# A change to a kernel

A Trainium2 kernel in raw Bass. Each change is traced through the code before it is run; then its result is given, and at the end why.

## The inputs

The reference program's inputs, by name, type and shape:

~~~text
x: float32 [16, 128, 128]
ctx_1024: float32 [16, 128, 128]
g_xattn: float32 [2]
g_ffn: float32 [2]
L0_xattn_w_q: float32 [128, 128]
L0_xattn_b_q: float32 [128]
L0_xattn_w_k: float32 [128, 128]
L0_xattn_b_k: float32 [128]
L0_xattn_w_v: float32 [128, 128]
L0_xattn_b_v: float32 [128]
L0_xattn_w_o: float32 [128, 128]
L0_xattn_b_o: float32 [128]
L0_ffn_gate_w: float32 [128, 64]
L0_ffn_shared_gate_w: float32 [128, 1]
L0_ffn_shared_gate_up_w: float32 [128, 512]
L0_ffn_shared_down_w: float32 [256, 128]
L0_ffn_expert_gate_up_w: float32 [64, 128, 128]
L0_ffn_expert_down_w: float32 [64, 64, 128]
L1_xattn_Wq: float32 [128, 128]
L1_xattn_bq: float32 [128]
L1_xattn_Wk: float32 [128, 128]
L1_xattn_bk: float32 [128]
L1_xattn_Wv: float32 [128, 128]
L1_xattn_bv: float32 [128]
L1_xattn_Wo: float32 [128, 128]
L1_xattn_bo: float32 [128]
L1_ffn_W: float32 [128, 128]
L1_ffn_b: float32 [128]
L1_ffn_V_r: float32 [128, 32]
L1_ffn_C: float32 [128, 32]
~~~

## The kernel

This version passes the check below. Parts that the changes do not touch are left out, as marked.

~~~python
from contextlib import ExitStack
import numpy as np
import concourse.bass as bass
from concourse import mybir
F32 = mybir.dt.float32
F16 = mybir.dt.float16
BF16 = mybir.dt.bfloat16
I32 = mybir.dt.int32
ALU = mybir.AluOpType
ACT = mybir.ActivationFunctionType
AXX = mybir.AxisListType.X
P = 128
NB = 16
D = 128
T = NB * P
HEADS, DH = 16, 8
G = 4
J = 4
SCALE = float(DH) ** -0.5
EXPERTS, TOPK, CAP = 64, 8, 64
# ... lines 21 to 23 left out
EG = 16
NG = EXPERTS // EG
DIG = 8
CH = NG * DIG
# ... lines 28 to 35 stand in the diff
    c[:, C_ID:C_ID + P] = np.eye(P)
# ... lines 37 to 50 stand in the diff
            return es.enter_context(nc.sbuf_tensor(name, shape, dt))
        def sem(name):
            return es.enter_context(nc.semaphore(name))
        bank = [es.enter_context(nc.psum_tensor(f"bank{i}", [P, 512], F32)) for i in range(8)]
        table = nc.dram_tensor("token_table", (T + 1, ROW), F32).ap()
# ... lines 56 to 75 stand in the diff
        negid_b = sb("negid_b", [P, P], BF16)
        tri_b = sb("tri_b", [P, P], BF16)
        ones_d = sb("ones_d", [P, G, 32])
        ident = CON[:, C_ID:C_ID + P]
# ... lines 80 to 87 stand in the diff
        KS = sb("KS", [P, 2, G, P], F16)
        VM = sb("VM", [P, 2, G, D])
        VM_p = VM[:, :, :, :].rearrange("p b g d -> p b (g d)")
        VM_blocks = [bass.AP(v.tensor, v.offset, [v.ap[0], [32, J], [D + DH, G], [1, DH]]) for v in (VM_p[:, 0, :], VM_p[:, 1, :])]
        NM = sb("NM", [P, G, J], BF16)
        E = STORE_B[:, :].rearrange("p (g n) -> p g n", g=G)
        RD = sb("RD", [P, D])
        CN = sb("CN", [P, 2, D])
        STATS = sb("STATS", [P, 2, 6])
        MV = sb("MV", [P, NB, 2])
        MV_now = sb("MV_now", [P, 2])
        RS3 = sb("RS3", [P, NB, 1])
        RS = RS3[:, :, 0]
        VE = sb("VE", [P, NB])
        NW = sb("NW", [P, 2, NB])
        TB = sb("TB", [P, NB, ROW])
        XNT = sb("XNT", [P, T])
        GW = sb("GW", [P, EXPERTS + 1])
        SGU = sb("SGU", [P, 2 * FS])
        SD = sb("SD", [P, 2, D])
        EGU = sb("EGU", [P, EXPERTS, 2 * FE])
        ED = sb("ED", [P, EXPERTS // 2, D])
        ROUTE = sb("ROUTE", [P, 4, NB, EXPERTS])
        LG = ROUTE[:, 0, :, :]
        LM = sb("LM", [P, NB, EXPERTS])
        MASK = sb("MASK", [P, NB, EXPERTS], BF16)
        POS = ROUTE[:, 1, :, :]
# ... lines 115 to 117 left out
        TOP = sb("TOP", [P, NB, 8])
        SUMS = sb("SUMS", [P, NB])
        SG = sb("SG", [P, NB])
        HOT = BIG[:, :].bitcast(F16).rearrange("p (w n e s) -> p w n e s", w=2, n=NB, s=DIG)
        GA = BIG[:, :].rearrange("p (c r) -> p c r", r=ROW)
# ... lines 123 to 135 left out
        HS = STORE_B[:, 1024:2048].rearrange("p (c n) -> p c n", c=2)
# ... lines 137 to 141 left out
        FWT = sb("FWT", [P, D])
        FVC = sb("FVC", [32, 2, D])
        zrow = sb("zrow", [1, ROW])
# ... lines 145 to 159 stand in the diff
        aggr_done, rs_step, rs_ready = sem("aggr_done"), sem("rs_step"), sem("rs_ready")
        zero_set, zero_st = sem("zero_set"), sem("zero_st")
        m_xn, m_tr, m_xt = sem("m_xn"), sem("m_tr"), sem("m_xt")
        m_lg, m_lgc, m_sub, m_exp, m_step, m_mask = (sem(n) for n in ("m_lg", "m_lgc", "m_sub", "m_exp", "m_step", "m_mask"))
        m_sg = sem("m_sg")
        m_pos, m_hot, m_ids, m_idx = sem("m_pos"), sem("m_hot"), sem("m_ids"), sem("m_idx")
        m_tab, m_tabw = sem("m_tab"), sem("m_tabw")
        g_in = [sem(f"g_in{g}") for g in range(NG)]
        g_tr, g_xt, g_up, g_tanh, g_h1, g_act, g_dn, g_yt, g_bk, g_ys, g_wd, g_own = (
            sem(n) for n in ("g_tr", "g_xt", "g_up", "g_tanh", "g_h1", "g_act", "g_dn", "g_yt", "g_bk", "g_ys", "g_wd", "g_own"))
        y_st = sem("y_st")
        h_mm, h_tanh, h_h1, h_act, h_dn, h_sh, h_x = (sem(n) for n in ("h_mm", "h_tanh", "h_h1", "h_act", "h_dn", "h_sh", "h_x"))
        p_in = [sem(f"p_in{i}") for i in range(4)]
        p_sum, p_x, p_st, p_mv = sem("p_sum"), sem("p_x"), sem("p_st"), sem("p_mv")
        f_w, f_wf, f_xn, f_tr, f_xt, f_mm, f_x = (sem(n) for n in ("f_w", "f_wf", "f_xn", "f_tr", "f_xt", "f_mm", "f_x"))
        f_st = [sem("f_st0"), sem("f_st1")]
        x_v = x.rearrange("(n p) d -> p n d", p=P)
        ctx_v = ctx.rearrange("(n p) d -> n p d", p=P)
# ... lines 178 to 180 left out
        def wait(eng, semaphore, value):
            if isinstance(value, int) and value <= 0:
                return
            eng.wait_ge(semaphore, value)
        def over_batches(eng, layer, step):
            def pair(i, last):
                for p in range(2):
                    step(i, p, NB * layer + 2 * i + p, last)
            pair(0, False)
            with eng.Fori(1, NB // 2 - 1) as i:
                pair(i, False)
            pair(NB // 2 - 1, True)
        block = es.enter_context(nc.Block())
# ... lines 194 to 200 stand in the diff
                b = i * 2 + p
                sp.dma_start(CXB[:, p, :], ctx_v[b, :, :]).then_inc(cx_in[p], 16)
            for p in range(2):
# ... lines 204 to 212 stand in the diff
            sp.dma_start(EGU[:, :, :], egu.rearrange("e h f -> h e f")).then_inc(ld_moe, 16)
            sp.dma_start(ED[:, :, :], edown.rearrange("(k u) i h -> (u i) k h", u=2)).then_inc(ld_moe, 16)
            sp.wait_ge(zero_set, 2)
            for n in range(4):
                sp.dma_start(parts_z[:, n * 4096:(n + 1) * 4096], ZERO).then_inc(zero_st, 16)
            sp.dma_start(table[0:1, :], zrow[:, :]).then_inc(zero_st, 16)
            with sp.Fori(1, NB // 2) as i:
                for p in range(2):
                    ctx_tile(i, p, i * 2 + p, False)
            sp.wait_ge(m_tab, 1)
            sp.dma_start(table[1:T + 1, :].rearrange("(n p) r -> p n r", p=P), TB[:, :, :]).then_inc(m_tabw, 16)
            for p in range(2):
                ctx_tile(0, p, NB + p, False)
            sp.wait_ge(y_st, 16 * CH)
            for n in range(NB):
                wait(sp, p_sum, n - 3)
                sp.dma_start(PART[:, n % 4, :], parts_v[n, :, :]).then_inc(p_in[n % 4], 16)
            with sp.Fori(1, NB // 2) as i:
                for p in range(2):
                    ctx_tile(i, p, i * 2 + (NB + p), False)
            for m in range(4):
                sp.wait_ge(f_x, m + 1)
                sp.dma_start(out_v[m], OT[:, m % 2, :, :]).then_inc(f_st[m % 2], 16)
            for s in f_st:
                sp.wait_ge(s, 32)
# ... lines 238 to 249 stand in the diff
            pool.memset(zrow[:, 0:D + EXPERTS], 0.0).then_inc(zero_set, 1)
            pool.wait_ge(zero_st, 80)
            pool.wait_ge(m_tabw, 16)
            for g in range(NG):
                pool.wait_ge(m_idx, 1)
                for s in range(DIG):
# ... lines 256 to 264 left out
                                            YS[:, c, :], None, bounds_check=T * TOPK - 1,
                                            oob_is_err=False).then_inc(y_st, 16)
# ... lines 267 to 308 stand in the diff
                                   start=True, stop=True)
                mm.then_inc(max_mm, 1)
            def scores(p, g, B):
                wait(pe, exp_done, B * 4 + (g - 1))
                t = bank[2 + g % 2]
                pe.matmul(t[:, :], KS[:, p, g, :], QM[:, p, g, :, :], start=True, stop=False)
                wait(pe, max_got, B * 4 + (g + 1))
                for j in range(J):
                    mm = pe.matmul(t[:, j * P:(j + 1) * P], NM[:, g, j:j + 1].to_broadcast([P, P]), negid_b[:, :],
                                   start=False, stop=(j == J - 1))
                mm.then_inc(score_mm, 1)
            def weighted(p, g, B):
                if g == 0:
                    wait(pe, ctx_done, B - 1)
                    wait(pe, v_done, B + 1)
                wait(pe, exp_done, B * 4 + (g + 1))
                acc = bank[5 + p]
                for j in range(J):
                    pe.matmul(acc[32 * j:32 * j + 32, 0:P], VM[:, p, g, 32 * j:32 * j + 32],
                              E[:, g, j * P:(j + 1) * P], start=(g == 0), stop=(g == G - 1), skip_group_check=True)
                for j in range(J):
                    mm = pe.matmul(acc[32 * j:32 * j + 32, P:2 * P], ones_d[:, g, :], E[:, g, j * P:(j + 1) * P],
                                   start=False, stop=(g == G - 1), skip_group_check=True)
                mm.then_inc(pv_mm, 1)
# ... lines 333 to 358 stand in the diff
                def step(i, p, B, last):
                    q = 1 - p
                    end = last and p == 1
                    first = isinstance(i, int) and i == 0 and p == 0
                    for g in range(G):
                        if g < 2:
                            max_pass(p, g + 2, B)
                        elif not end:
# ... lines 367 to 369 left out
                        elif not end:
                            scores(q, 0, B + 1)
                        if g > 0:
# ... lines 373 to 388 stand in the diff
                                o_project(layer, q, B - 1, x_done, B - 1)
                        if layer == 0 and first and g == 0:
                            pe.wait_ge(bias_set, 3)
                over_batches(pe, layer, step)
                weighted(1, G - 1, B0 + NB - 1)
                o_project(layer, 1, B0 + NB - 1, x_done, B0 + NB - 1)
            attention(0)
            for m in range(4):
                pe.wait_ge(m_xn, m + 1)
                pe.wait_ge(x_done, NB)
                for n in range(4):
                    mm = pe.transpose(bank[m][:, n * P:(n + 1) * P], TB[:, 4 * m + n, 0:D], ident)
                mm.then_inc(m_tr, 1)
            pe.wait_ge(ld_moe, 80)
            for m in range(4):
                pe.wait_ge(m_xt, m + 1)
                for n in range(4):
                    t = 4 * m + n
                    mm = pe.matmul(bank[4 + m][:, n * 65:(n + 1) * 65], XNT[:, t * P:(t + 1) * P], GW[:, :],
                                   start=True, stop=True)
                mm.then_inc(m_lg, 1)
# ... lines 410 to 418 left out
            def shared_down(m):
# ... lines 420 to 422 left out
                for n in range(4):
                    for c in range(2):
                        mm = pe.matmul(bank[4][:, n * P:(n + 1) * P], HS[:, c, n * P:(n + 1) * P], SD[:, c, :],
# ... lines 426 to 429 left out
            for h in range(2):
                pe.matmul(bank[6 + h][:, :], tri_b[:, :], MASK[:, 8 * h:8 * h + 8, :], start=True, stop=False)
                for t in range(8 * h + 7):
                    lo = max(8 * h, t + 1)
                    n = 8 * h + 8 - lo
                    mm = pe.matmul(bank[6 + h][:, (lo - 8 * h) * 64:512], ones_b[:, :],
# ... lines 436 to 438 left out
            for t in range(NB):
                pe.wait_ge(m_hot, t + 1)
                for g in range(NG):
                    mm = pe.matmul(bank[5][:, g * P:(g + 1) * P], HOT[:, 0, t, EG * g:EG * g + EG, :],
# ... lines 443 to 448 left out
            def expert_in(g):
                pe.wait_ge(g_in[g], 16 * DIG)
                for h in range(2):
# ... lines 452 to 455 left out
                    for s in range(4):
                        mm = pe.transpose(bank[h][:, s * P:(s + 1) * P], GA[:, g * DIG + 4 * h + s, 0:D], ident)
                    mm.then_inc(g_tr, 1)
            def expert_up(g):
# ... lines 460 to 462 left out
                for k in range(EG // 2):
                    for w in range(2):
                        for u in range(2):
                            e = 2 * k + u
                            mm = pe.matmul(bank[2 + w][64 * u:64 * u + 64, k * CAP:(k + 1) * CAP],
# ... lines 468 to 470 left out
            def expert_down(g):
# ... lines 472 to 477 left out
                for u in range(2):
                    o = bank[4 + u][:, :].rearrange("p (s k a) -> p s k a", s=DIG, k=EG // 2)
                    for k in range(EG // 2):
                        mm = pe.matmul(o[:, :, k, :], ED[64 * u:64 * u + 64, g * (EG // 2) + k, :],
# ... lines 482 to 484 left out
            def expert_back(g):
                pe.wait_ge(g_yt, g + 1)
                for h in range(2):
# ... lines 488 to 491 left out
                    for s in range(4):
                        mm = pe.transpose(bank[6 + h][:, s * P:(s + 1) * P],
                                          YT[:, 4 * h + s, :, :, :].rearrange("p k u a -> p (k u a)"), ident)
                    mm.then_inc(g_bk, 1)
# ... lines 496 to 503 left out
            for m in range(4):
# ... lines 505 to 507 left out
                pe.wait_ge(x_done, 2 * NB)
                for n in range(4):
                    mm = pe.transpose(bank[m % 2][:, n * P:(n + 1) * P], TB[:, 4 * m + n, 0:D], ident)
                mm.then_inc(f_tr, 1)
                pe.wait_ge(f_xt, m + 1)
                if m >= 2:
                    pe.wait_ge(f_x, m - 1)
                for n in range(4):
# ... lines 516 to 560 stand in the diff
                act.activation(E[:, g, :], bank[2 + g % 2][:, :], ACT.Exp, scale=SCALE).then_inc(exp_done, 1)
# ... lines 562 to 590 stand in the diff
                act.wait_ge(m_tr, m + 1)
                act.activation(XNT[:, m * 512:(m + 1) * 512], bank[m][:, :], ACT.Copy).then_inc(m_xt, 1)
            act.wait_ge(m_sub, 1)
            act.activation(LM[:, :, :], LM[:, :, :], ACT.Exp).then_inc(m_exp, 1)
            act.activation(SG[:, :], SG[:, :], ACT.Tanh, scale=0.5).then_inc(m_exp, 1)
            for m in range(4):
                for c in range(2):
# ... lines 598 to 600 left out
                    act.activation(TS_[:, c, :], bank[c][:, :], ACT.Tanh, scale=0.5).then_inc(h_tanh, 1)
            for g in range(NG):
                for h in range(2):
# ... lines 604 to 606 left out
                    act.activation(XG[:, g % 2, 4 * h:4 * h + 4, :], bank[h][:, :].rearrange("p (s n) -> p s n", s=4),
                                   ACT.Copy).then_inc(g_xt, 1)
# ... lines 609 to 611 left out
                act.activation(TG[:, :], bank[2][:, :], ACT.Tanh, scale=0.5).then_inc(g_tanh, 1)
# ... lines 613 to 615 left out
                for u in range(2):
                    act.activation(YT[:, :, :, u, :], bank[4 + u][:, :].rearrange("p (s k a) -> p s k a", s=DIG, a=DIG),
                                   ACT.Copy).then_inc(g_own, 1)
# ... lines 619 to 621 left out
            for m in range(4):
                act.wait_ge(f_tr, m + 1)
                act.activation(XNT[:, m * 512:(m + 1) * 512], bank[m % 2][:, :], ACT.Copy).then_inc(f_xt, 1)
        @block.vector
        def _(dve):
            steps_taken = [0]
            def rsqrt_of_variances(lo, hi):
                def link(ins):
                    steps_taken[0] += 1
                    ins.then_inc(rs_step, 1)
                    dve.wait_ge(rs_step, steps_taken[0])
                c = slice(lo, hi)
                link(dve.tensor_scalar(VE[:, c], MV[:, c, 1], EPS, None, ALU.add))
                link(dve.tensor_scalar(RS[:, c].bitcast(I32), VE[:, c].bitcast(I32), -0.5, RSQRT_SEED, ALU.mult, ALU.add))
                for n in range(3):
# ... lines 637 to 639 left out
                    ins = dve.scalar_tensor_tensor(out=RS[:, c], in0=NW[:, 1, c], scalar=1.5, in1=RS[:, c],
                                                   op0=ALU.add, op1=ALU.mult)
                    if n < 2:
                        link(ins)
                ins.then_inc(rs_ready, 1)
            def normalised(i, p, B):
                wait(dve, tr_mm, B - 1)
# ... lines 647 to 660 stand in the diff
                if n >= 2:
                    dve.wait_ge(mv_done, n - 1)
# ... lines 663 to 665 left out
                if n == 3:
# ... lines 667 to 669 left out
                    for p in range(2):
                        normalised(0, p, p)
# ... lines 672 to 677 stand in the diff
            def output_biases():
                dve.wait_ge(bias_mm, 1)
                dve.wait_ge(ld_b, 32)
                dve.tensor_tensor(WF[:, :], bank[6][:, 2 * D:3 * D], FWT[:, :], ALU.add).then_inc(bias_set, 1)
# ... lines 682 to 719 stand in the diff
                dve.reciprocal(RD[:, :], bank[5 + p][:, D:2 * D]).then_inc(recip_done, 1)
            def normalise_context(p, B):
                wait(dve, recip_done, B + 1)
                wait(dve, o_mm, B - 1)
                dve.tensor_tensor(CN[:, p, :], bank[5 + p][:, 0:D], RD[:, :], ALU.mult).then_inc(ctx_done, 1)
            def residual(layer, i, p, B):
                wait(dve, o_mm, B + 1)
                b = i * 2 + p
                dve.scalar_tensor_tensor(out=X[:, b, :], in0=bank[7][:, 0:D], scalar=TH[:, layer:layer + 1],
                                         in1=X[:, b, :], op0=ALU.mult, op1=ALU.add).then_inc(x_done, 1)
            def before_statistics(layer, B):
                wait(dve, x_done, B + 1)
                wait(dve, mv_done, B + (NB + NB * layer - 1))
            def before_mean_variance(layer, B):
                wait(dve, stat_done, B + (NB + NB * layer + 1))
                wait(dve, mv_done, B + (NB + NB * layer))
            def statistics(layer, i, p, B):
                dve.bn_stats(STATS[:, p, :], X[:, i * 2 + p, :]).then_inc(stat_done, 1)
            def mean_variance(layer, i, p, B):
                dve.bn_aggr(MV_now[:, :], STATS[:, p, :]).then_inc(aggr_done, 1)
            def keep_mean_variance(layer, i, p, B):
                wait(dve, aggr_done, B + 1)
                dve.tensor_copy(MV[:, i * 2 + p, :], MV_now[:, :]).then_inc(mv_done, 1)
            def attention(layer):
                B0 = NB * layer
# ... lines 745 to 801 stand in the diff
                dve.wait_ge(mv_done, NB * (2 * layer + 2))
            attention(0)
            rsqrt_of_variances(0, NB)
            dve.wait_ge(rs_ready, 3)
            for t in range(NB):
                ins = dve.tensor_scalar(TB[:, t, 0:D], X[:, t, :], MV[:, t, 0:1], RS[:, t:t + 1], ALU.subtract, ALU.mult)
                if t % 4 == 3:
                    ins.then_inc(m_xn, 1)
            step_n = [0]
            def link(ins):
                step_n[0] += 1
                ins.then_inc(m_step, 1)
# ... lines 814 to 820 left out
            for t in range(NB):
                ins = dve.max(TOP[:, t, :], LG[:, t, :])
            link(ins)
            for t in range(NB):
                ins = dve.match_replace(POS[:, t, :], TOP[:, t, :], LG[:, t, :], -3.0e38)
            dve.tensor_tensor(LM[:, :, :], LG[:, :, :], TOP[:, :, 0:1].to_broadcast([P, NB, EXPERTS]),
                              ALU.subtract).then_inc(m_sub, 1)
# ... lines 828 to 838 left out
            for h in range(2):
                ins = dve.tensor_copy(POS[:, 8 * h:8 * h + 8, :].rearrange("p n e -> p (n e)"), bank[6 + h][:, :])
# ... lines 841 to 918 left out
            for n in range(NB):
# ... lines 920 to 923 left out
                dve.scalar_tensor_tensor(out=X[:, n, :], in0=ysum[:, n % 2, :], scalar=TH[:, 2:3], in1=X[:, n, :],
                                         op0=ALU.mult, op1=ALU.add).then_inc(p_x, 1)
# ... lines 926 to 935 left out
            for t in range(NB):
                ins = dve.tensor_scalar(TB[:, t, 0:D], X[:, t, :], MV[:, t, 0:1], RS[:, t:t + 1], ALU.subtract, ALU.mult)
                if t % 4 == 3:
                    ins.then_inc(f_xn, 1)
            for m in range(4):
# ... lines 941 to 943 left out
                dve.scalar_tensor_tensor(out=OT[:, m % 2, :, :].rearrange("p n d -> p (n d)"), in0=bank[2 + m % 2][:, :],
                                         scalar=TH[:, 3:4], in1=X[:, 4 * m:4 * m + 4, :].rearrange("p n d -> p (n d)"),
                                         op0=ALU.mult, op1=ALU.add).then_inc(f_x, 1)
def kernel(x, ctx_1024, g_xattn, g_ffn, L0_xattn_w_q, L0_xattn_b_q, L0_xattn_w_k, L0_xattn_b_k, L0_xattn_w_v,
           L0_xattn_b_v, L0_xattn_w_o, L0_xattn_b_o, L0_ffn_gate_w, L0_ffn_shared_gate_w, L0_ffn_shared_gate_up_w,
           L0_ffn_shared_down_w, L0_ffn_expert_gate_up_w, L0_ffn_expert_down_w, L1_xattn_Wq, L1_xattn_bq,
           L1_xattn_Wk, L1_xattn_bk, L1_xattn_Wv, L1_xattn_bv, L1_xattn_Wo, L1_xattn_bo, L1_ffn_W, L1_ffn_b,
# ... lines 951 to 958 stand in the diff
              (a(L1_xattn_Wq).T, a(L1_xattn_Wk).T, a(L1_xattn_Wv).T, a(L1_xattn_Wo).T, a(L1_xattn_bq), a(L1_xattn_bk),
               a(L1_xattn_bv), a(L1_xattn_bo))]
    data = {
# ... lines 962 to 973 stand in the diff
        "sdown": a(L0_ffn_shared_down_w),
        "egu": a(L0_ffn_expert_gate_up_w),
        "edown": a(L0_ffn_expert_down_w),
# ... lines 977 to 982 left out
    for name, v in data.items():
        v = np.ascontiguousarray(v)
# ... lines 985 to 987 left out
    program(nc, out=out, **aps)
    r = run_bass_kernel_spmd(nc, [arrays], core_ids=[0])
    return r.results[0]["out_0"].reshape(NB, P, D)
~~~

## The check

Each version is built for the chip and then run in the instruction-level simulator with its race detector on. The run must end, and the outputs must be finite and agree with the reference within bounds. A version can fail by a data race, a semaphore race, a deadlock, NaN or inf, wrong values, a read of memory that it has not written, or a refusal by the build. The simulator fills memory that was never written with NaN and refuses most reads of bytes that still belong to an earlier tile.

## Change 1, to the kernel above

~~~diff
--- before.py
+++ after.py
@@ -28,8 +28,8 @@
 ROW = 256
 EPS = 1e-5
 RSQRT_SEED = float(0x5F3759DF)
-C_ID, C_TRI, C_QUAD, C_KLO, C_QLO, C_SPLIT, C_OWN, C_DIG, C_TOK, C_TOK8 = 0, 128, 256, 260, 261, 262, 265, 281, 289, 305
-NCONST = 321
+C_ID, C_TRI, C_QUAD, C_OWN, C_DIG, C_TOK, C_TOK8 = 0, 128, 256, 260, 276, 284, 300
+NCONST = 316
 def shape_constants():
     c = np.zeros((P, NCONST), np.float32)
     p = np.arange(P)
@@ -37,14 +37,12 @@
     c[:, C_TRI:C_TRI + P] = p[:, None] < p[None, :]
     for j in range(J):
         c[:, C_QUAD + j] = p // 32 == j
-    c[:, C_KLO] = (p % 32) // 8 >= 2
-    c[:, C_QLO] = (p // 8) % 2 == 1
     c[:, C_OWN:C_OWN + EG] = p[:, None] // DIG == np.arange(EG)[None, :]
     c[:, C_DIG:C_DIG + DIG] = np.arange(DIG)
     c[:, C_TOK:C_TOK + NB] = p[:, None] + P * np.arange(NB)[None, :] + 1
     c[:, C_TOK8:C_TOK8 + NB] = TOPK * (p[:, None] + P * np.arange(NB)[None, :])
     return c
-def program(nc, x, ctx, consts, wrep, wv, wo, brep, brow, bvcol, gates, gate_w, sgu, sdown, egu, edown,
+def program(nc, x, ctx, consts, wqkvo, bcol, brow, gates, gate_w, sgu, sdown, egu, edown,
             ffn_wt, ffn_vt, ffn_ct, out):
     with ExitStack() as es:
         def sb(name, shape, dt=F32):
@@ -56,20 +54,14 @@
         parts = nc.dram_tensor("expert_parts", (T * TOPK, D), F32).ap()
         X = sb("X", [P, NB, D])
         CON = sb("CON", [P, NCONST])
-        WREP = sb("WREP", [P, 2, 2, 512])
-        WV = sb("WV", [P, 2, D])
-        WO = sb("WO", [P, 2, D])
+        W = sb("W", [P, 2, 4, D])
+        BC = sb("BC", [P, 2, 3])
         NBO = 3 * D
-        NBR = 2 * 2 * 512 + NBO
         BIG = sb("BIG", [P, 8192])
         BR = BIG[:, 0:NBO]
         BR_rest = BIG[:, NBO:2 * NBO]
         BR_part = BIG[:, 2 * NBO:3 * NBO].bitcast(BF16).rearrange("p (k n) -> p k n", k=2)
-        BQK = sb("BQK", [P, 16])
-        BQ_rest = sb("BQ_rest", [P, 16])
-        BQ3 = sb("BQ3", [P, 3, 16], BF16)
-        B3 = sb("B3", [P, NBR], BF16)
-        BVC = sb("BVC", [P, 2])
+        B3 = sb("B3", [P, NBO], BF16)
         GT = sb("GT", [P, 4])
         TH = sb("TH", [P, 4])
         ones_b = sb("ones_b", [P, P], BF16)
@@ -80,8 +72,9 @@
         CXB = sb("CXB", [P, 2, D])
         XN = sb("XN", [P, 2, D])
         XC = sb("XC", [P, 2, 2 * D])
-        LO = sb("LO", [P, 2, 512], F16)
-        QS = sb("QS", [P, 1, 512], F16)
+        HL = sb("HL", [P, 2, 2, P], F16)
+        SEL = sb("SEL", [P, 2, 2, G, P], F16)
+        QS = sb("QS", [P, 512], F16)
         STORE_A = sb("STORE_A", [P, 2048])
         STORE_B = sb("STORE_B", [P, 2048])
         QM = STORE_A[:, :].bitcast(F16).rearrange("p (b g j q) -> p b g j q", b=2, g=G, j=J)
@@ -145,15 +138,15 @@
         OT = EGU[:, 0:8, :].rearrange("p (b n) d -> p b n d", b=2)
         ld_con, ld_w, ld_b, ld_moe, ld_ffn = (sem(n) for n in ("ld_con", "ld_w", "ld_b", "ld_moe", "ld_ffn"))
         ld_x = [sem(f"ld_x{m}") for m in range(4)]
-        ld_w0, ld_w1, ld_bqk, bqk_set, bqk_in = (sem(n) for n in ("ld_w0", "ld_w1", "ld_bqk", "bqk_set", "bqk_in"))
+        ld_w0, sel_zero, vm_zero, sel_set = sem("ld_w0"), sem("sel_zero"), sem("vm_zero"), sem("sel_set")
         cx_in = [sem("cx_in0"), sem("cx_in1")]
         const_set, dve_set, bias_mm, bias_set = sem("const_set"), sem("dve_set"), sem("bias_mm"), sem("bias_set")
         gates_done = sem("gates_done")
         max_mm, max_got, score_mm, exp_done, pv_mm = (sem(n) for n in ("max_mm", "max_got", "score_mm", "exp_done", "pv_mm"))
         xn_done, tr_mm, xc_done = sem("xn_done"), sem("tr_mm"), sem("xc_done")
-        q_mm, q_low, q_split = sem("q_mm"), sem("q_low"), sem("q_split")
-        q_masked, q_masked3 = sem("q_masked"), sem("q_masked3")
-        k_mm, k_low, k_split = sem("k_mm"), sem("k_low"), sem("k_split")
+        qk_mm, hi_done, split_done = sem("qk_mm"), sem("hi_done"), sem("split_done")
+        qs_mm, q_stacked, q_masked = sem("qs_mm"), sem("q_stacked"), sem("q_masked")
+        ks_mm, k_stacked = sem("ks_mm"), sem("k_stacked")
         v_mm, v_done = sem("v_mm"), sem("v_done")
         recip_done, ctx_done, o_mm, x_done, stat_done, mv_done = (
             sem(n) for n in ("recip_done", "ctx_done", "o_mm", "x_done", "stat_done", "mv_done"))
@@ -194,7 +187,6 @@
         @block.sync
         def _(sp):
             sp.dma_start(X[:, 0:4, :], x_v[:, 0:4, :]).then_inc(ld_x[0], 16)
-            sp.dma_start(BQK[:, :], brep.rearrange("(p c) -> p c", p=P)).then_inc(ld_bqk, 16)
             sp.dma_start(CON[:, :], consts).then_inc(ld_con, 16)
             def ctx_tile(i, p, B, last):
                 wait(sp, tr_mm, B - 1)
@@ -204,9 +196,9 @@
                 ctx_tile(0, p, p, False)
             for m in range(1, 4):
                 sp.dma_start(X[:, 4 * m:4 * m + 4, :], x_v[:, 4 * m:4 * m + 4, :]).then_inc(ld_x[m], 16)
-            sp.wait_ge(bqk_set, 2)
-            for k in range(3):
-                sp.dma_start(B3[32 * k:32 * k + 1, 0:2048], BQ3[:, k, :]).then_inc(bqk_in, 16)
+            sp.wait_ge(ld_w, 16)
+            sp.wait_ge(ld_ffn, 48)
+            sp.wait_ge(ld_b, 32)
             sp.dma_start(GW[:, :], gate_w).then_inc(ld_moe, 16)
             sp.dma_start(SGU[:, :], sgu).then_inc(ld_moe, 16)
             sp.dma_start(SD[:, :, :], sdown.rearrange("(c p) d -> p c d", p=P)).then_inc(ld_moe, 16)
@@ -238,12 +230,13 @@
         @block.gpsimd
         def _(pool):
             pool.memset(ones_b[:, :], 1.0).then_inc(const_set, 1)
-            pool.memset(B3[:, :], 0.0).then_inc(bqk_set, 1)
+            pool.memset(SEL[:, :, :, :, :], 0.0).then_inc(sel_zero, 1)
+            pool.memset(VM[:, :, :, :], 0.0).then_inc(vm_zero, 1)
             pool.memset(ones_d[:, :, :], 0.0).then_inc(const_set, 1)
             pool.wait_ge(const_set, 2)
             for g in range(G):
                 pool.memset(ones_d[:, g, g * DH:(g + 1) * DH], 1.0).then_inc(const_set, 1)
-            pool.memset(VM[:, :, :, :], 0.0).then_inc(const_set, 1)
+            pool.memset(B3[:, :], 0.0).then_inc(const_set, 1)
             pool.memset(zrow[:, :], float(T * TOPK)).then_inc(const_set, 1)
             pool.memset(ZERO, 0.0).then_inc(zero_set, 1)
             pool.wait_ge(const_set, 8)
@@ -267,42 +260,44 @@
         @block.tensor
         def _(pe):
             def output_biases():
-                pe.wait_ge(ld_w, 48)
+                pe.wait_ge(ld_w, 16)
                 pe.wait_ge(ld_ffn, 48)
                 for layer in range(2):
-                    pe.matmul(bank[6][:, layer * D:(layer + 1) * D], BVC[:, layer:layer + 1].to_broadcast([P, P]),
-                              WO[:, layer, :], start=True, stop=True)
+                    pe.matmul(bank[6][:, layer * D:(layer + 1) * D], BC[:, layer, 2:3].to_broadcast([P, P]),
+                              W[:, layer, 3, :], start=True, stop=True)
                 pe.matmul(bank[6][:, 2 * D:3 * D], FVC[:, 0, :], FVC[:, 1, :], start=True, stop=True).then_inc(bias_mm, 1)
             def transposes(layer, i, p, B):
                 wait(pe, xn_done, B + 1)
                 pe.wait_ge(cx_in[p], i * 16 + (NB // 2 * layer + 1) * 16)
-                wait(pe, v_done, B)
+                wait(pe, split_done, B)
+                wait(pe, x_done, B - 3)
                 pe.transpose(bank[7][:, 0:D], XN[:, p, :], ident)
                 pe.transpose(bank[7][:, D:2 * D], CXB[:, p, :], ident).then_inc(tr_mm, 1)
-            def project(layer, which, moving, last_out):
+            def v_project(layer, p, B):
+                pe.matmul(bank[7][:, 0:D], XC[:, p, D:2 * D], W[:, layer, 2, :], start=True, stop=True).then_inc(v_mm, 1)
+            def qk_project(layer, p, B):
+                wait(pe, xc_done, B + 1)
+                for which in range(2):
+                    mm = pe.matmul(bank[7][:, (1 + which) * D:(2 + which) * D], W[:, layer, which, :],
+                                   XC[:, p, which * D:(which + 1) * D], start=True, stop=True)
+                mm.then_inc(qk_mm, 1)
+            def stack(which, done):
                 for g in range(G):
-                    pe.matmul(bank[4][:, g * P:(g + 1) * P], WREP[:, layer, which, g * P:(g + 1) * P], moving,
-                              start=True, stop=False)
-                    off = (layer * 2 + which) * 512 + g * P
-                    mm = pe.matmul(bank[4][:, g * P:(g + 1) * P], B3[:, off:off + P], ones_b[:, :],
-                                   start=False, stop=True)
-                mm.then_inc(last_out, 1)
-            def q_project(layer, p, B):
-                wait(pe, xc_done, B + 1)
-                wait(pe, k_split, B)
-                project(layer, 0, XC[:, p, 0:D], q_mm)
-            def k_project(layer, p, B):
-                wait(pe, q_split, B + 1)
-                project(layer, 1, XC[:, p, D:2 * D], k_mm)
-            def v_project(layer, p, B):
-                wait(pe, xc_done, B + 1)
-                wait(pe, x_done, B - 2)
-                pe.matmul(bank[7][:, 0:D], XC[:, p, D:2 * D], WV[:, layer, :], start=True, stop=True).then_inc(v_mm, 1)
+                    for part in range(2):
+                        mm = pe.matmul(bank[4][:, g * P:(g + 1) * P], SEL[:, which, part, g, :], HL[:, which, part, :],
+                                       start=(part == 0), stop=(part == 1))
+                mm.then_inc(done, 1)
+            def q_stack(B):
+                wait(pe, split_done, B + 1)
+                wait(pe, k_stacked, B)
+                stack(0, qs_mm)
+            def k_stack(B):
+                wait(pe, q_stacked, B + 1)
+                stack(1, ks_mm)
             def max_pass(p, g, B):
                 if g == 0:
                     wait(pe, q_masked, B + 1)
-                    wait(pe, q_masked3, B + 1)
-                    wait(pe, k_split, B + 1)
+                    wait(pe, k_stacked, B + 1)
                 wait(pe, max_got, B * 4 + (g - 1))
                 for j in range(J):
                     mm = pe.matmul(bank[g % 2][:, j * P:(j + 1) * P], QM[:, p, g, j, :], KS[:, p, g, :],
@@ -333,26 +328,29 @@
             def o_project(layer, p, B, read, value):
                 wait(pe, ctx_done, B + 1)
                 wait(pe, read, value)
-                off = 2048 + layer * D
-                pe.matmul(bank[7][:, 0:D], CN[:, p, :], WO[:, layer, :], start=True, stop=False)
+                off = layer * D
+                pe.matmul(bank[7][:, 0:D], CN[:, p, :], W[:, layer, 3, :], start=True, stop=False)
                 pe.matmul(bank[7][:, 0:D], ones_b[:, :], B3[:, off:off + D], start=False, stop=True).then_inc(o_mm, 1)
             def attention(layer):
                 B0 = NB * layer
                 pe.wait_ge(ld_con, 16)
                 transposes(layer, 0, 0, B0)
                 if layer == 0:
-                    pe.wait_ge(ld_w0, 16)
-                    pe.wait_ge(bqk_in, 48)
-                    pe.wait_ge(const_set, 8)
+                    pe.wait_ge(ld_w0, 32)
                 else:
-                    pe.wait_ge(ld_w1, 16)
-                q_project(layer, 0, B0)
-                k_project(layer, 0, B0)
-                if layer == 0:
-                    output_biases()
+                    pe.wait_ge(ld_w, 16)
+                qk_project(layer, 0, B0)
                 v_project(layer, 0, B0)
                 transposes(layer, 0, 1, B0 + 1)
-                q_project(layer, 1, B0 + 1)
+                if layer == 0:
+                    pe.wait_ge(sel_set, 1)
+                q_stack(B0)
+                k_stack(B0)
+                qk_project(layer, 1, B0 + 1)
+                if layer == 0:
+                    pe.wait_ge(const_set, 8)
+                    output_biases()
+                q_stack(B0 + 1)
                 max_pass(0, 0, B0)
                 max_pass(0, 1, B0)
                 scores(0, 0, B0)
@@ -373,16 +371,21 @@
                             weighted(p, g - 1, B)
                         elif not first:
                             weighted(q, G - 1, B - 1)
+                        if g == 0 and not last:
+                            transposes(layer, i + 1, p, B + 2)
                         if g == 0 and not end:
-                            k_project(layer, q, B + 1)
+                            k_stack(B + 1)
+                        if g == 1 and not last:
+                            qk_project(layer, p, B + 2)
+                        if g == 1 and not end:
+                            if last:
+                                wait(pe, x_done, B - 1)
                             v_project(layer, q, B + 1)
-                        if g == 1 and not last:
-                            transposes(layer, i + 1, p, B + 2)
-                        if g == 2 and not last:
-                            q_project(layer, p, B + 2)
+                        if g == 3 and not last:
+                            q_stack(B + 2)
                         if g == 3 and not first:
                             if not last:
-                                o_project(layer, q, B - 1, xc_done, B + 3)
+                                o_project(layer, q, B - 1, split_done, B + 3)
                             elif p == 0:
                                 o_project(layer, q, B - 1, v_done, B + 2)
                             else:
@@ -516,45 +519,45 @@
                     t = 4 * m + n
                     pe.matmul(bank[2 + m % 2][:, n * P:(n + 1) * P], XNT[:, t * P:(t + 1) * P], WF[:, :],
                               start=True, stop=False)
-                    mm = pe.matmul(bank[2 + m % 2][:, n * P:(n + 1) * P], ones_b[:, :], B3[:, 2048 + 2 * D:NBR],
+                    mm = pe.matmul(bank[2 + m % 2][:, n * P:(n + 1) * P], ones_b[:, :], B3[:, 2 * D:NBO],
                                    start=False, stop=True)
                 mm.then_inc(f_mm, 1)
         @block.scalar
         def _(act):
-            act.dma_start(WREP[:, 0, :, :], wrep[:, 0, :, :]).then_inc(ld_w0, 16)
-            act.dma_start(WV[:, :, :], wv).then_inc(ld_w, 16)
-            act.dma_start(WO[:, :, :], wo).then_inc(ld_w, 16)
-            act.dma_start(BVC[:, :], bvcol).then_inc(ld_w, 16)
+            act.dma_start(W[:, 0, :, :], wqkvo[:, 0, :, :]).then_inc(ld_w0, 16)
+            act.dma_start(BC[:, :, :], bcol).then_inc(ld_w0, 16)
+            act.dma_start(W[:, 1, :, :], wqkvo[:, 1, :, :]).then_inc(ld_w, 16)
             act.dma_start(GT[:, :], gates.rearrange("(a n) -> a n", a=1).to_broadcast([P, 4])).then_inc(ld_b, 16)
             act.dma_start(BR[:, :], brow.rearrange("(a n) -> a n", a=1).to_broadcast([P, NBO])).then_inc(ld_b, 16)
             act.dma_start(FWT[:, :], ffn_wt).then_inc(ld_ffn, 16)
             act.dma_start(FVC[:, 0, :], ffn_vt).then_inc(ld_ffn, 16)
             act.dma_start(FVC[:, 1, :], ffn_ct).then_inc(ld_ffn, 16)
-            act.dma_start(WREP[:, 1, :, :], wrep[:, 1, :, :]).then_inc(ld_w1, 16)
             act.wait_ge(ld_b, 32)
             act.activation(TH[:, :], GT[:, :], ACT.Tanh).then_inc(gates_done, 1)
             def transposed(p, B):
                 wait(act, tr_mm, B + 1)
                 wait(act, v_mm, B - 1)
                 act.activation(XC[:, p, :], bank[7][:, 0:2 * D], ACT.Copy).then_inc(xc_done, 1)
-            def q_low_part(B):
-                wait(act, q_mm, B + 1)
-                wait(act, q_split, B)
-                act.activation(LO[:, 0, :], bank[4][:, :], ACT.Copy, scale=CON[:, C_QLO:C_QLO + 1]).then_inc(q_low, 1)
-            def k_low_part(B):
-                wait(act, k_mm, B + 1)
-                wait(act, k_split, B)
-                act.activation(LO[:, 1, :], bank[4][:, :], ACT.Copy, scale=CON[:, C_KLO:C_KLO + 1]).then_inc(k_low, 1)
-            def q_mask3(p, B):
-                wait(act, q_split, B + 1)
-                wait(act, score_mm, B * 4 - 4)
-                act.activation(QM[:, p, :, J - 1, :], QS[:, 0, :].rearrange("p (g q) -> p g q", g=G), ACT.Copy,
-                               scale=CON[:, C_QUAD + J - 1:C_QUAD + J]).then_inc(q_masked3, 1)
             def values(p, B):
                 wait(act, v_mm, B + 1)
                 wait(act, pv_mm, B * 4 - 4)
                 act.activation(VM_blocks[p], bank[7][:, 0:D].rearrange("p (j g d) -> p j g d", j=J, g=G),
                                ACT.Copy).then_inc(v_done, 1)
+            def high_parts(layer, B):
+                wait(act, qk_mm, B + 1)
+                wait(act, ks_mm, B)
+                act.activation(HL[:, 0, 0, :], bank[7][:, D:2 * D], ACT.Identity, bias=BC[:, layer, 0:1])
+                act.activation(HL[:, 1, 0, :], bank[7][:, 2 * D:3 * D], ACT.Identity,
+                               bias=BC[:, layer, 1:2]).then_inc(hi_done, 1)
+            def q_stack_out(B):
+                wait(act, qs_mm, B + 1)
+                wait(act, q_masked, B)
+                act.activation(QS[:, :], bank[4][:, :], ACT.Copy).then_inc(q_stacked, 1)
+            def k_stack_out(p, B):
+                wait(act, ks_mm, B + 1)
+                wait(act, score_mm, B * 4 - 4)
+                act.activation(KS[:, p, :, :].rearrange("p g k -> p (g k)"), bank[4][:, :],
+                               ACT.Copy).then_inc(k_stacked, 1)
             def exponentials(g, B):
                 wait(act, score_mm, B * 4 + (g + 1))
                 wait(act, pv_mm, B * 4 + (g - 3))
@@ -562,29 +565,34 @@
             def attention(layer):
                 B0 = NB * layer
                 transposed(0, B0)
-                q_low_part(B0)
-                k_low_part(B0)
-                q_mask3(0, B0)
+                if layer == 0:
+                    act.wait_ge(vm_zero, 1)
+                    act.wait_ge(ld_w0, 32)
                 values(0, B0)
+                high_parts(layer, B0)
                 transposed(1, B0 + 1)
-                q_low_part(B0 + 1)
+                q_stack_out(B0)
+                k_stack_out(0, B0)
+                high_parts(layer, B0 + 1)
                 exponentials(0, B0)
                 def step(i, p, B, last):
                     end = last and p == 1
                     q = 1 - p
                     for g in range(G):
+                        if g == 0 and not end:
+                            q_stack_out(B + 1)
                         if g < 3:
                             exponentials(g + 1, B)
                         elif not end:
                             exponentials(0, B + 1)
+                        if g == 0 and not last:
+                            transposed(p, B + 2)
                         if g == 0 and not end:
-                            q_mask3(q, B + 1)
-                            k_low_part(B + 1)
+                            k_stack_out(q, B + 1)
+                        if g == 1 and not end:
                             values(q, B + 1)
                         if g == 1 and not last:
-                            transposed(p, B + 2)
-                        if g == 2 and not last:
-                            q_low_part(B + 2)
+                            high_parts(layer, B + 2)
                 over_batches(act, layer, step)
             attention(0)
             for m in range(4):
@@ -647,14 +655,6 @@
                 b = i * 2 + p
                 dve.tensor_scalar(XN[:, p, :], X[:, b, :], MV[:, b, 0:1], RS3[:, b, :],
                                   ALU.subtract, ALU.mult).then_inc(xn_done, 1)
-            dve.wait_ge(ld_bqk, 16)
-            dve.tensor_copy(BQ3[:, 0, :], BQK[:, :]).then_inc(dve_set, 1)
-            dve.wait_ge(dve_set, 1)
-            dve.tensor_tensor(BQ_rest[:, :], BQK[:, :], BQ3[:, 0, :], ALU.subtract).then_inc(dve_set, 1)
-            dve.wait_ge(dve_set, 2)
-            dve.tensor_copy(BQ3[:, 1, :], BQ_rest[:, :]).then_inc(dve_set, 1)
-            dve.wait_ge(dve_set, 3)
-            dve.tensor_tensor(BQ3[:, 2, :], BQ_rest[:, :], BQ3[:, 1, :], ALU.subtract).then_inc(bqk_set, 1)
             for n in range(NB):
                 if n % 4 == 0:
                     dve.wait_ge(ld_x[n // 4], 16)
@@ -672,6 +672,15 @@
                     dve.wait_ge(ld_con, 16)
                     dve.tensor_scalar(negid_b[:, :], ident, -1.0, None, ALU.mult).then_inc(dve_set, 1)
                     dve.tensor_copy(tri_b[:, :], CON[:, C_TRI:C_TRI + P]).then_inc(dve_set, 1)
+                    dve.wait_ge(sel_zero, 1)
+                    rows = ident.rearrange("p (j g d) -> p j g d", j=J, g=G)
+                    for g in range(G):
+                        for part in range(2):
+                            for t in range(2):
+                                for which, term in ((0, 2 * t + part), (1, 2 * part + t)):
+                                    out_rows = SEL[:, which, part, g, :].rearrange("p (j t d) -> p j t d", j=J, t=4)
+                                    ins = dve.tensor_copy(out_rows[:, :, term, :], rows[:, :, g, :])
+                    ins.then_inc(sel_set, 1)
             dve.wait_ge(mv_done, NB)
             rsqrt_of_variances(4, NB)
             dve.wait_ge(rs_ready, 2)
@@ -682,38 +691,36 @@
                 dve.tensor_tensor(BR[:, 0:2 * D], bank[6][:, 0:2 * D], BR[:, 0:2 * D], ALU.add).then_inc(bias_set, 1)
                 dve.wait_ge(bias_set, 2)
                 dve.tensor_copy(BR_part[:, 0, :], BR[:, :]).then_inc(dve_set, 1)
+                dve.wait_ge(dve_set, 3)
+                dve.tensor_tensor(BR_rest[:, :], BR[:, :], BR_part[:, 0, :], ALU.subtract).then_inc(dve_set, 1)
+                dve.wait_ge(dve_set, 4)
+                dve.tensor_copy(BR_part[:, 1, :], BR_rest[:, :]).then_inc(dve_set, 1)
+                dve.wait_ge(dve_set, 5)
+                dve.tensor_tensor(BR[:, :], BR_rest[:, :], BR_part[:, 1, :], ALU.subtract).then_inc(dve_set, 1)
                 dve.wait_ge(dve_set, 6)
-                dve.tensor_tensor(BR_rest[:, :], BR[:, :], BR_part[:, 0, :], ALU.subtract).then_inc(dve_set, 1)
-                dve.wait_ge(dve_set, 7)
-                dve.tensor_copy(BR_part[:, 1, :], BR_rest[:, :]).then_inc(dve_set, 1)
-                dve.wait_ge(dve_set, 8)
-                dve.tensor_tensor(BR[:, :], BR_rest[:, :], BR_part[:, 1, :], ALU.subtract).then_inc(dve_set, 1)
-                dve.wait_ge(dve_set, 9)
-                dve.tensor_copy(B3[0:1, 2048:NBR], BR_part[0:1, 0, :])
-                dve.tensor_copy(B3[32:33, 2048:NBR], BR_part[32:33, 1, :])
-                dve.tensor_copy(B3[64:65, 2048:NBR], BR[64:65, :]).then_inc(bias_set, 1)
+                dve.wait_ge(const_set, 8)
+                dve.tensor_copy(B3[0:1, 0:NBO], BR_part[0:1, 0, :])
+                dve.tensor_copy(B3[32:33, 0:NBO], BR_part[32:33, 1, :])
+                dve.tensor_copy(B3[64:65, 0:NBO], BR[64:65, :]).then_inc(bias_set, 1)
             def maxima(g, B):
                 wait(dve, max_mm, B * 4 + (g + 1))
                 wait(dve, score_mm, B * 4 + (g - 3))
                 dve.tensor_reduce(NM[:, g, :], bank[g % 2][:, :].rearrange("p (j k) -> p j k", j=J), AXX,
                                   ALU.max).then_inc(max_got, 1)
-            def q_parts(B):
-                wait(dve, q_low, B + 1)
-                wait(dve, q_masked, B)
-                wait(dve, q_masked3, B)
-                dve.tensor_tensor(QS[:, 0, :], bank[4][:, :], LO[:, 0, :], ALU.subtract).then_inc(q_split, 1)
+            def low_parts(layer, B):
+                wait(dve, hi_done, B + 1)
+                for which in range(2):
+                    ins = dve.scalar_tensor_tensor(out=HL[:, which, 1, :], in0=bank[7][:, (1 + which) * D:(2 + which) * D],
+                                                   scalar=BC[:, layer, which:which + 1], in1=HL[:, which, 0, :],
+                                                   op0=ALU.add, op1=ALU.subtract)
+                ins.then_inc(split_done, 1)
             def q_mask(p, B):
-                wait(dve, q_split, B + 1)
+                wait(dve, q_stacked, B + 1)
                 wait(dve, score_mm, B * 4 - 4)
-                for j in range(J - 1):
-                    ins = dve.tensor_scalar(QM[:, p, :, j, :], QS[:, 0, :].rearrange("p (g q) -> p g q", g=G),
+                for j in range(J):
+                    ins = dve.tensor_scalar(QM[:, p, :, j, :], QS[:, :].rearrange("p (g q) -> p g q", g=G),
                                             CON[:, C_QUAD + j:C_QUAD + j + 1], None, ALU.mult)
                 ins.then_inc(q_masked, 1)
-            def k_parts(p, B):
-                wait(dve, k_low, B + 1)
-                wait(dve, score_mm, B * 4 - 4)
-                dve.tensor_tensor(KS[:, p, :, :].rearrange("p g k -> p (g k)"), bank[4][:, :], LO[:, 1, :],
-                                  ALU.subtract).then_inc(k_split, 1)
             def reciprocals(p, B):
                 wait(dve, pv_mm, B * 4 + 4)
                 wait(dve, ctx_done, B)
@@ -745,57 +752,55 @@
                 if layer > 0:
                     for p in range(2):
                         normalised(0, p, B0 + p)
-                q_parts(B0)
+                low_parts(layer, B0)
                 q_mask(0, B0)
-                k_parts(0, B0)
+                low_parts(layer, B0 + 1)
                 if layer == 0:
                     output_biases()
                 maxima(0, B0)
                 maxima(1, B0)
-                q_parts(B0 + 1)
                 def step(i, p, B, last):
                     q = 1 - p
                     end = last and p == 1
                     first = isinstance(i, int) and i == 0
                     one_back = i - 1 if p == 0 else i
+                    alone = first and p == 0
                     for g in range(G):
-                        if g == 0 and not first:
-                            residual(layer, i - 1, p, B - 2)
+                        if g == 0 and not last:
+                            normalised(i + 1, p, B + 2)
+                        if g == 3 and not alone:
+                            residual(layer, one_back, q, B - 1)
+                            before_statistics(layer, B - 1)
                         if g == 1 and not first:
-                            before_statistics(layer, B - 2)
+                            before_mean_variance(layer, B - 2)
                         if g < 2:
                             maxima(g + 2, B)
                         elif not end:
                             maxima(g - 2, B + 1)
                         if g == 0 and not end:
                             q_mask(q, B + 1)
-                        if g == 1:
-                            if not first:
-                                statistics(layer, i - 1, p, B - 2)
-                            if not end:
-                                k_parts(q, B + 1)
-                        if g == 2 and not (first and p == 0):
-                            if not first:
-                                before_mean_variance(layer, B - 2)
+                        if g == 1 and not first:
+                            mean_variance(layer, i - 1, p, B - 2)
+                        if g == 1 and not alone:
                             reciprocals(q, B - 1)
-                            if not first:
-                                mean_variance(layer, i - 1, p, B - 2)
+                        if g == 1 and not first:
+                            keep_mean_variance(layer, i - 1, p, B - 2)
+                        if g == 1 and not alone:
                             normalise_context(q, B - 1)
-                            if not first:
-                                keep_mean_variance(layer, i - 1, p, B - 2)
-                        if g == 0 and not last:
-                            normalised(i + 1, p, B + 2)
-                        if g == 3 and not last:
-                            q_parts(B + 2)
+                        if g == 2 and not last:
+                            low_parts(layer, B + 2)
+                        if g == 3 and not alone:
+                            statistics(layer, one_back, q, B - 1)
                 over_batches(dve, layer, step)
                 n = NB // 2 - 1
                 B1 = B0 + NB - 1
                 reciprocals(1, B1)
                 normalise_context(1, B1)
                 for p in range(2):
-                    residual(layer, n, p, B1 - 1 + p)
-                    before_statistics(layer, B1 - 1 + p)
-                    statistics(layer, n, p, B1 - 1 + p)
+                    if p == 1:
+                        residual(layer, n, p, B1 - 1 + p)
+                        before_statistics(layer, B1 - 1 + p)
+                        statistics(layer, n, p, B1 - 1 + p)
                     before_mean_variance(layer, B1 - 1 + p)
                     mean_variance(layer, n, p, B1 - 1 + p)
                     keep_mean_variance(layer, n, p, B1 - 1 + p)
@@ -951,8 +956,6 @@
            L1_ffn_V_r, L1_ffn_C):
     import concourse.bacc as bacc
     from concourse.bass_utils import run_bass_kernel_spmd
-    g, j, t, d = np.meshgrid(np.arange(G), np.arange(J), np.arange(4), np.arange(DH), indexing="ij")
-    cols = ((J * j + g) * DH + d + 0 * t).reshape(-1)
     a = np.asarray
     layers = [(a(L0_xattn_w_q), a(L0_xattn_w_k), a(L0_xattn_w_v), a(L0_xattn_w_o), a(L0_xattn_b_q), a(L0_xattn_b_k),
                a(L0_xattn_b_v), a(L0_xattn_b_o)),
@@ -962,12 +965,9 @@
         "x": a(x).reshape(T, D),
         "ctx": a(ctx_1024).reshape(T, D),
         "consts": shape_constants(),
-        "wrep": np.stack([np.stack([w[0][:, cols], w[1][:, cols]], 1) for w in layers], 1),
-        "wv": np.stack([w[2] for w in layers], 1),
-        "wo": np.stack([w[3] for w in layers], 1),
-        "brep": np.concatenate([w[k][cols] for w in layers for k in (4, 5)]),
+        "wqkvo": np.stack([np.stack(w[0:4], 1) for w in layers], 1),
+        "bcol": np.stack([np.stack(w[4:7], 1) for w in layers], 1),
         "brow": np.concatenate([layers[0][7], layers[1][7], a(L1_ffn_b)]),
-        "bvcol": np.stack([w[6] for w in layers], 1),
         "gates": np.concatenate([a(g_xattn), a(g_ffn)]),
         "gate_w": np.concatenate([a(L0_ffn_gate_w), a(L0_ffn_shared_gate_w)], 1),
         "sgu": a(L0_ffn_shared_gate_up_w),
~~~

### Trace

1. Hunks in order.
- Constants: C_KLO, C_QLO and C_SPLIT go; NCONST becomes 316.
- Buffers: `W` [P,2,4,D] and `BC` [P,2,3] replace WREP, WV, WO and BVC; `B3` shrinks to 384 columns; `HL`, `SEL` are new; `LO` goes; `QS` loses a dim.
- Semaphores: sel_zero, vm_zero, sel_set, qk_mm, hi_done, split_done, qs_mm, q_stacked, ks_mm, k_stacked replace the q_/k_ low and split set.
- sync: the BQ3 copies go; waits on ld_w, ld_ffn, ld_b come in. gpsimd: memsets of SEL and VM move; B3 counts in const_set.
- tensor: Q and K projections go to bank 7 columns 128:384, then selection matmuls fill bank 4. The loop order changes.
- vector: SEL copies, low_parts, all four masks, residual in the same step as its context.
- Host: wqkvo, bcol.

2. Constants. TRI 128, QUAD 256 to 259, OWN 260 to 275, DIG 276 to 283, TOK 284 to 299, TOK8 300 to 315. The total is 316, so no overlap.

3. Host layouts. `np.stack(w[0:4], 1)` is (D,4,D), stacked over layers (D,2,4,D), which is W. `bcol` is (D,2,3), which is BC. `W[:, layer, which, :]` as stationary gives outputs on partitions, so a per-partition bias is right; V keeps tokens on partitions.

4. Does SEL reproduce the old row order? The old column for (g,j,t,d) was (4j+g)*8+d. Now `rows[:, :, g, :]` picks ident column (4j+g)*8+d and lands at j*32+term*8+d. Q terms `2 * t + part` are hi,lo,hi,lo; K terms `2 * part + t` are hi,hi,lo,lo. The products are hi·hi, lo·hi, hi·lo, lo·lo: the full product. Each (which, part, g) block fills two of four terms; the rest come from the memset behind `dve.wait_ge(sel_zero, 1)`. The 32nd copy carries sel_set, and PE waits for it before q_stack(0).

5. Operand legality. `ACT.Identity` with `bias=BC[:, layer, 0:1]` reads PSUM and writes fp16 SBUF; the Trainium skill's ScalarE page puts identity in every table set. low_parts has one PSUM tensor input, one SBUF tensor and a pointer scalar, and the PSUM page allows one PSUM input. SEL and HL are both fp16. Each bank 4 group is part 0 with start, then part 1, adjacent, so no other start clears its bits in between.

6. Initial counts. const_set: ones_b 1, ones_d 2, four slices 6, B3 7, zrow 8; the 8 holds. dve_set: negid 1, tri 2, then 3, 4, 5, 6, each matching its wait. B3 writes follow `dve.wait_ge(const_set, 8)`. VM: ACT waits vm_zero before values(0). BC: ACT and PE wait ld_w0 at 32, the full total of two DMAs; DVE reads BC after hi_done, hence after ACT's wait. W layer 0 feeds output_biases after ld_w0; layer 1 after ld_w 16.

7. Prologue. PE: transposes(0), qk(0), v(0), transposes(1), q_stack(0), k_stack(0), qk(1), biases, q_stack(1). ACT: transposed(0), values(0), high_parts(0), transposed(1), q_stack_out(0), k_stack_out(0), high_parts(1). DVE: low_parts(0), q_mask(0), low_parts(1), biases.
Can transposes(1) overwrite V(0) in bank 7? It waits split_done 1, which follows hi_done 1, which follows values(0) on ACT's strict FIFO. Closed. HL is single-buffered, but high_parts(1) waits ks_mm 1, and k_stack(0) follows q_stack(0). The biases on DVE wait bias_mm, which PE reaches after qk(1) without needing DVE. No cycle.

8. Middle trip, step B, bank 7. PE g0 transposes(B+2) waits split_done B+2 and x_done B-1. The last bank 7 write was o_project(B-2), read by residual(B-2), which raises x_done to B-1. Good.
- g1: qk_project waits xc_done B+3, so ACT has read columns 0:256; v_project(B+1) follows.
- ACT values(B+1) waits v_mm B+2, then high_parts waits qk_mm B+3; PE is then finished with the bank.
- low_parts(B+2) starts on hi_done. ACT's next bank 7 read waits tr_mm B+4.
- g3: o_project(B-1) waits split_done B+3, covering low_parts and, through ACT order, values(B+1).
- residual(B-1) waits o_mm B; transposes(B+3) waits x_done B.
Each bank 7 access pair on different engines is ordered, so no collision of the kind the PSUM page describes.

9. Middle trip, bank 4 and stacks. q_stack(B+2) waits k_stacked B+2, from k_stack_out(B+1) in ACT g0. k_stack(B+1) waits q_stacked B+2. QS waits q_masked of the previous batch. QM[p] and KS[p] are rewritten after score_mm 4B-4 for their batch, the last scores two batches back. XC: transposed(B+3) waits v_mm B+2, so v_project(B+1), now late, has read its slot. XN: normalised(B+2) waits tr_mm B+1.

10. Is there a cycle? PE g0 k_stack(B+1) needs ACT q_stack_out(B+1), which needs qs_mm from the previous step and q_mask(B), also previous. PE g1 scores(2,B) needs maxima(2,B), before q_mask in DVE g0. PE g2 max_pass needs q_masked B+2, after q_stacked in ACT g0. DVE g1 reciprocals(B-1) needs pv_mm 4B, from PE g0. DVE g3 residual(B-1) stands before maxima(1,B+1), but o_project needs ctx_done B from DVE g1 and split_done B+3 from DVE g2; PE's g3 scores(q,0) needs only maxima(0,B+1) from g2. No cycle. Lines 367 to 369 are left out; their scores call is inferred from the surrounding branches.

11. Statistics. At step B, statistics(B-1) follows x_done B and mv_done covering batch B-3, so its STATS slot is free. mean_variance(B-2) waits for its own stat_done and the previous mv_done, so MV_now is free. keep waits aggr_done. `one_back` with q gives batch B-1 for either p.

12. First and last trips. B=0 is alone: no residual. B=1 does residual(0) after o_project(0) with split_done 4. B=14: no transposes, so v_project(15) itself waits x_done 13, which is residual(12), the last bank 7 reader. o_project(13) waits v_done 16. B=15: o_project(14) waits x_done 14; residual(14) and statistics(14) run in the loop. The tail finishes mean 14, then residual, statistics and mean 15; the `p == 1` guard leaves nothing doubled.

13. Layer 1. B0=16: transposes(16) follows xn_done 17, issued after DVE's expert work; q_stack(16) waits split_done 17, which passes through ACT's high_parts(16), behind all its expert reads of bank 4. Counts ks_mm 16 and k_stacked 16 are already met. In output_biases bank 6 is read before bias_set 3, awaited by PE in the first g0, ahead of weighted(1,0,1).

14. SBUF shrinks: 8192 (WREP), 2048 (WV, WO), 4096 (B3), 2048 (LO) out; 4096 (W), 4096 (SEL), 1024 (HL) in.

15. No fault stands. The riskiest access is the write of transposes into bank 7 with v_done no longer awaited; `wait(pe, split_done, B)` together with `wait(pe, x_done, B - 3)` closes it through ACT's order and low_parts. The forecast is a pass, with residual doubt in the left-out lines.

Verdict before the run: it passes the check (chance of passing: 89 in 100).

### Result

The version passed the check.

## Why change 1 passed

A near version failed with a data race:

~~~text
PsumBankConflict: PSUM bank conflict (core 0): Activation READ(bank7) and the earlier PE WRITE(bank7) both use PSUM bank 7, partitions 0-31, and nothing orders them: the earlier instruction is PE instruction #3 and engine Activation is only synchronized with PE instructions through #2.
Prior Instruction I-428 :  PE Matmult wait:S[ld_w0]>=32 out=[dt.float32@bank7_set:[[512, 128], [1, 128]]] in=[dt.float32@W_set+256:[[1024, 128], [1, 128]], dt.float32@XC_set+128:[[512, 128], [1, 128]]] start_tensor_calc=True stop_tensor_calc=True tile_size=(128, 128) tile_position=(0, 0)  update:S[v_mm]++1
[cut]
~~~

From that version to this one (the hunks that bear on the fault; 6 others are left out):

~~~diff
--- before.py
+++ after.py
@@ -274,9 +274,5 @@
                 pe.transpose(bank[7][:, 0:D], XN[:, p, :], ident)
                 pe.transpose(bank[7][:, D:2 * D], CXB[:, p, :], ident).then_inc(tr_mm, 1)
-            def v_project(layer, p, B, last):
-                if last:
-                    wait(pe, x_done, B - 2)
-                else:
-                    wait(pe, xc_done, B + 2)
+            def v_project(layer, p, B):
                 pe.matmul(bank[7][:, 0:D], XC[:, p, D:2 * D], W[:, layer, 2, :], start=True, stop=True).then_inc(v_mm, 1)
             def qk_project(layer, p, B):
@@ -344,6 +340,6 @@
                 else:
                     pe.wait_ge(ld_w, 16)
-                v_project(layer, 0, B0, True)
                 qk_project(layer, 0, B0)
+                v_project(layer, 0, B0)
                 transposes(layer, 0, 1, B0 + 1)
                 if layer == 0:
~~~

The weak place is the start of attention. `v_project` writes `bank[7][:, 0:D]`, the columns that `transposed(0, B0)` is copying out, and it also reads `XC`, which that copy fills. `v_project` has no `xc_done` wait of its own. Order comes from `wait(pe, xc_done, B + 1)` in `qk_project`, which now runs just before it. PE takes its matmuls in program order, as the Trainium skill's TensorE page states, so V cannot overtake that wait.

The near version called `v_project(layer, 0, B0, True)` ahead of `qk_project`. With `last` true its wait was `wait(pe, x_done, B - 2)`, which is -2 at B0 = 0 and is dropped. After two transposes, PE instruction #3 was that matmul, held only by `wait:S[ld_w0]>=32`. The message says Activation was synchronized with PE through #2, the `tr_mm` transpose; the reader is therefore most likely `transposed(0)`, which the cut message does not name.

In the loop `qk_project(layer, p, B + 2)` gives V(B+1) the same cover. In the last pair `wait(pe, x_done, B - 1)` covers V(15). The deciding rule, ordered access per bank, is in the message and on the PSUM page.

On a chip. No chip run of this version is shown, and a pass in the simulator leaves that open.

The trace in hindsight. Step 8 stated this cover, for the middle trip: "qk_project waits xc_done B+3, so ACT has read columns 0:256; v_project(B+1) follows." Step 7 listed qk(0) before v(0) but did not say that this order is what protects the first copy, and step 15 named the transposes as riskiest instead.

Step 7's "without needing DVE" holds only from qk(1) on: before that, PE needs `xn_done` 2, `sel_set` 1 and `split_done` 1, all from DVE. DVE issues all three ahead of `output_biases`, so there is still no cycle. Step 1 says that the memset of `SEL` moves; it is new.

Step 10's scores calls rest on left-out lines, as it says; step 13's expert reads of bank 4 rest partly on left-out lines. The pass settles both for the simulator.

To carry over. When matmuls that share a PSUM bank are reordered, find for each the wait that follows the previous reader's completion, on the first trip too, where a wait with a value of zero or less is dropped. A matmul without its own wait is covered only by one that an earlier PE instruction made.
